# A change to a kernel

A Trainium2 kernel in raw Bass for eight cores. Each change is traced through the code before it is run; then its result is given, and at the end why.

## The inputs

From the reference program:

~~~python
kernel_name = 'mk_seq_preln_d1_jaxref_1024_16c090'
def setup_inputs(seed: int = 0):
    np.random.seed(seed)
    _w = jnp.asarray
    def _L0_attn_setup():
        import jax, jax.numpy as jnp
        import numpy as np
        HEADS = 16
        def fenwick_mask(T):
            m = np.zeros((T, T), dtype=bool)
            for i in range(T):
                j = i + 1
                while j <= T:
                    m[i, j - 1] = True
                    j += j & -j
                step = 1
                while i - step >= 0:
                    m[i, i - step] = True
                    step *= 2
            m &= np.tril(np.ones((T, T), dtype=bool))
            return jnp.asarray(m)
        key = jax.random.key(seed)
        ks = jax.random.split(key, 4)
        B, T, C = (2, 2048, 1024)
        x = jax.random.normal(ks[0], (B, T, C), dtype=jnp.float32)
        W_qkv = jax.random.normal(ks[1], (C, 3 * C), dtype=jnp.float32) * C ** (-0.5)
        b_qkv = jnp.zeros((3 * C,), dtype=jnp.float32)
        W_proj = jax.random.normal(ks[2], (C, C), dtype=jnp.float32) * C ** (-0.5)
        b_proj = jnp.zeros((C,), dtype=jnp.float32)
        return {'x': x, 'W_qkv': W_qkv, 'b_qkv': b_qkv, 'W_proj': W_proj, 'b_proj': b_proj}
    _L0_attn_in = _L0_attn_setup()
    def _L0_ffn_setup():
        import jax, jax.numpy as jnp
        import numpy as np
        D_MODEL = 1024
        M = 64
        INNER = 16
        key = jax.random.key(seed)
        ks = jax.random.split(key, 9)
        def init(k, shape, fan_in):
            bound = 1.0 / np.sqrt(fan_in)
            return jax.random.uniform(k, shape, jnp.float32, -bound, bound)
        x = jax.random.normal(ks[0], (16, 4096, D_MODEL), dtype=jnp.float32)
        Win = init(ks[1], (D_MODEL, M), D_MODEL)
        bin_ = init(ks[2], (M,), D_MODEL)
        W1 = init(ks[3], (M, INNER), 1)
        b1 = init(ks[4], (M, INNER), 1)
        W2 = init(ks[5], (M, INNER), INNER)
        b2 = init(ks[6], (M,), INNER)
        Wout = init(ks[7], (M, D_MODEL), M)
        bout = init(ks[8], (D_MODEL,), M)
        return {'x': x, 'Win': Win, 'bin_': bin_, 'W1': W1, 'b1': b1, 'W2': W2, 'b2': b2, 'Wout': Wout, 'bout': bout}
    _L0_ffn_in = _L0_ffn_setup()
    _d = {
        "L0_attn_x": _L0_attn_in["x"],
        "L0_attn_W_qkv": _L0_attn_in["W_qkv"],
        "L0_attn_b_qkv": _L0_attn_in["b_qkv"],
        "L0_attn_W_proj": _L0_attn_in["W_proj"],
        "L0_attn_b_proj": _L0_attn_in["b_proj"],
        "L0_ffn_Win": _L0_ffn_in["Win"],
        "L0_ffn_bin_": _L0_ffn_in["bin_"],
        "L0_ffn_W1": _L0_ffn_in["W1"],
        "L0_ffn_b1": _L0_ffn_in["b1"],
        "L0_ffn_W2": _L0_ffn_in["W2"],
        "L0_ffn_b2": _L0_ffn_in["b2"],
        "L0_ffn_Wout": _L0_ffn_in["Wout"],
        "L0_ffn_bout": _L0_ffn_in["bout"],
    }
    _x0 = _d["L0_attn_x"]
    _d["L0_attn_x"] = jax.random.normal(jax.random.fold_in(jax.random.key(seed), 1), (16, 2048, 1024), dtype=_x0.dtype)
    del _x0
    return _d
~~~

## The kernel

This version passes the check below. Parts that the changes do not touch are left out, as marked.

~~~python
import contextlib
import numpy as np
import concourse.bass as bass
import concourse.mybir as mybir
from concourse.bass_utils import run_bass_kernel_spmd
F32 = mybir.dt.float32
BF16 = mybir.dt.bfloat16
AF = mybir.ActivationFunctionType
OP = mybir.AluOpType
T, CH, BPC, NCORE = 2048, 256, 2, 8
C, H = 1024, 16
TPC = CH // 128
NCH = T // CH
NDC = C // 128
NIDX = BPC * NCH
NTL = NIDX * TPC
SLOT = 66
VA_W = H * SLOT
HPB = 6
RING = 5
XR = 4
FAR = (1024, 512, 256)
FAR0 = HPB * SLOT
NEG, KEEP = 0.0, 3.0e38
WARM = 32
# ... lines 26 to 38 left out
def qg_of(t):
    return t % (NCH * TPC)
def far_of(t):
    return [o for o in FAR if qg_of(t) * 128 >= o]
FARS = [sum(len(far_of(u)) for u in range(t)) for t in range(NTL + 1)]
FART = [sum(len(far_of(u)) > 0 for u in range(t)) for t in range(NTL + 1)]
FARD = [sum(len(far_of(u)) > 1 for u in range(min(t, NTL - 3))) for t in range(NTL + 1)]
FARV = [sum(len(far_of(u)) + (len(far_of(u)) == 3) for u in range(t)) for t in range(NTL + 1)]
# ... lines 47 to 64 left out
JOBS = pool_jobs()
JOBNO = {j: k for k, j in enumerate(JOBS)}
def build_program():
    nc = bass.Bass("TRN2", target_bir_lowering=False)
    def din(name, shape):
        return nc.dram_tensor(name, shape, F32, kind="ExternalInput").ap()
# ... lines 71 to 80 left out
    d_y = nc.dram_tensor("y", [BPC, T, C], F32, kind="ExternalOutput").ap()
    st = contextlib.ExitStack()
    def sbt(n, w, dt, p=128):
        return st.enter_context(nc.sbuf_tensor(n, [p, w], dt))
    def sem(n):
        return st.enter_context(nc.semaphore("m_" + n))
    def view(t, off, *dims):
        return bass.AP(t, off, [[t.shape[1], 128], *[list(d) for d in dims]])
    with st:
# ... lines 90 to 128 left out
        po = st.enter_context(nc.psum_tensor("p_o", [128, 3 * 512], F32))
        psc = [st.enter_context(nc.psum_tensor(f"p_sc{k}", [128, 512], F32)) for k in range(2)]
        pool3 = [st.enter_context(nc.psum_tensor(f"p_job{k}", [128, 512], F32)) for k in range(3)]
# ... lines 132 to 140 left out
        m_x1, m_q, m_k, m_v = sem("x1"), sem("q"), sem("k"), sem("v")
        m_sc, m_pv, m_fs, m_fa = sem("scores"), sem("pv"), sem("far_scores"), sem("far_added")
        m_pj, m_bp = sem("proj"), sem("bproj_mm")
        m_wi, m_w2, m_wo = sem("win"), sem("w2"), sem("wout")
        m_lv1, m_rs1, m_lv2, m_rs2 = sem("ln1_log"), sem("ln1_rstd"), sem("ln2_log"), sem("ln2_rstd")
        m_x1e, m_qe, m_ve = sem("xT_copied"), sem("q_copied"), sem("v_copied")
        m_exp, m_fx = sem("exp"), sem("far_exp")
        m_wie, m_h, m_w2e = sem("s_copied"), sem("hidden"), sem("g_copied")
        m_const, m_w2x, m_bvt, m_bpd = sem("const"), sem("w2_expanded"), sem("bv_columns"), sem("bproj_summed")
        m_bs1, m_mv1, m_n1 = sem("ln1_bn"), sem("ln1_mv"), sem("ln1_norm")
        m_bs2, m_mv2, m_n2 = sem("ln2_bn"), sem("ln2_mv"), sem("ln2_norm")
        m_ke, m_pad, m_e = sem("k_copied"), sem("q_padded"), sem("far_qk")
        m_qz = [sem(f"q_padded_in{i}") for i in range(TPC)]
        m_fd = sem("far_sets_added")
        m_mask, m_rc, m_on = sem("masked"), sem("o_recip"), sem("o_norm")
        m_r1, m_r2 = sem("resid1"), sem("resid2")
        m_ltr, m_lta, m_ltd, m_hd = sem("last_tr"), sem("last_act"), sem("last_dve"), sem("hidden_dve")
        m_xb, m_fv = sem("x_bias"), sem("far_values")
        nc.const_aps.register(F32, -8.0, cst[:, 0:1])
        nc.const_aps.register(F32, 1e-5, cst[:, 1:2])
        nc.const_aps.register(F32, 0.0, cst[:, 2:3])
        def x_tile(c, i):
            o = ((c % XR) * TPC + i) * C
            return xbuf[:, o:o + C]
        def x_half(t, g):
            o = ((t // TPC % XR) * TPC + t % TPC) * C + g * 512
            return xbuf[:, o:o + 512]
        def vslot(t):
            return (t % (RING * TPC)) * VA_W
        def far_set(t, j, w0, w):
            if t < NTL - 3 or t % 2 == 0:
                return tmp[:, j * VA_W + w0:j * VA_W + w0 + w]
            return (bpb[:, :].bitcast(BF16), xn1, xT)[j][:, w0:w0 + w]
        def kcol(dc, t):
            return dc * RING * CH + (t % (RING * TPC)) * 128
        def copied(job):
            k, c, j = job
            if k in ("Q", "K"):
                return (m_qe if k == "Q" else m_ke), 8 * c + 2 * j + 2
            if k == "PJ":
                return m_r1, 4 * c + j + 1
            if k == "BP":
                return m_bpd, j + 1
            s, per = {"X1": (m_x1e, 2), "V": (m_ve, 4), "WI": (m_wie, 1),
                      "W2": (m_w2e, 1), "WO": (m_r2, 4)}[k]
            return s, per * c + j + 1
        def bank_of(k, c, j):
            return pool3[JOBNO[(k, c, j)] % 3]
# ... lines 189 to 191 left out
            def dram(d, c, i):
                r = (c % NCH) * CH + i * 128
                return d[c // NCH, r:r + 128, :]
            def load_x(c, i):
                if c >= XR:
                    sp.wait_ge(m_dy[c % XR][i], 16 * (c // XR))
                sp.dma_start(x_tile(c, i), dram(d_x, c, i)).then_inc(m_dx[c % XR][i], 16)
            def store_y(c, i):
                sp.wait_ge(m_r2, 4 * c + 2 * i + 2)
                sp.dma_start(dram(d_y, c, i), x_tile(c, i)).then_inc(m_dy[c % XR][i], 16)
# ... lines 202 to 213 left out
            def x1_t(c, i):
                sp.wait_ge(m_n1, 2 * c + i + 1)
                if i == 0:
                    sp.wait_ge(m_v, 4 * (c - 1))
                sp.dma_start_transpose(view(xT, (c % 2) * NDC * CH + i * 128, (CH, NDC), (1, 128)),
                                       xn1[:, i * C:(i + 1) * C]).then_inc(m_x1t[i], 16)
            def x2_t(c, i):
                sp.wait_ge(m_n2, 2 * c + i + 1)
                if c:
                    sp.wait_ge(m_wi, c)
                else:
                    sp.wait_ge(m_bp, 2)
                sp.dma_start_transpose(view(xT2, i * 128, (CH, NDC), (1, 128)),
                                       xn2[:, i * C:(i + 1) * C]).then_inc(m_x2t[i], 16)
            def o_t(t):
                sp.wait_ge(m_on, t + 1)
                if t:
                    sp.wait_ge(m_pj, 2 * t)
                sp.dma_start_transpose(view(oT, 0, (128, NDC), (1, 128)), obuf[:, 0:C]).then_inc(m_ott, 16)
            def pad_q(c, i):
                z0 = i * NDC * 256
                sp.wait_ge(m_qe, 8 * c + 8)
                sp.wait_ge(m_sc, 8 * (TPC * (c - 1) + i + 1))
                for k in range(2):
                    p = slice(64 * k, 64 * k + 64)
                    dst = qZ[p, z0:z0 + NDC * 256].rearrange("p (d z q) -> p d z q", d=NDC, z=2)[:, :, k, :]
                    src = qT[p, :].rearrange("p (d i q) -> p d i q", d=NDC, i=TPC)[:, :, i, :]
                    sp.dma_start(dst, src).then_inc(m_qz[i], 16)
# ... lines 242 to 283 left out
        def _(pool):
            def by_dc(d, lo, hi):
                return d.rearrange("(n p) c -> p n c", p=128)[:, :, lo:hi]
            def into(t, wd, lo, hi):
                return t[:, :].rearrange("p (n c) -> p n c", c=wd)[:, :, lo:hi]
# ... lines 289 to 297 left out
            def add_bias(c, i):
                pool.wait_ge(m_n1, 2 * c + i + 1)
                for g in range(4):
                    xq = x_half(TPC * c + i, g // 2)[:, (g % 2) * 256:(g % 2) * 256 + 256]
                    pool.tensor_add(xq, xq, bpb[:, g * 256:(g + 1) * 256]).then_inc(m_xb)
            def far_values(t):
                offs = far_of(t)
                for j, o in enumerate(offs):
                    if j == 0:
# ... lines 307 to 317 left out
                    for g in range(4):
                        w0 = g * 4 * SLOT
                        pool.tensor_mul(far_set(t, j, w0, 4 * SLOT), vaug[:, v0 + w0:v0 + w0 + 4 * SLOT],
                                        view(sct, (t % TPC) * 48 + j * 16 + 4 * g, (1, 4), (0, SLOT))).then_inc(m_fv)
                if len(offs) == 3:
                    for g in range(4):
                        w0 = g * 4 * SLOT
                        if g == 0 and t < NTL - 3:
                            pool.wait_ge(m_fd, FARD[t + 1])
                        pool.wait_ge(m_fv, 4 * FARV[t] + 9 + g)
                        pool.tensor_add(far_set(t, 0, w0, 4 * SLOT), far_set(t, 0, w0, 4 * SLOT),
                                        far_set(t, 2, w0, 4 * SLOT)).then_inc(m_fv)
            pool.wait_ge(m_bpd, 2)
            for i in range(TPC):
# ... lines 332 to 342 left out
        def _(dve):
            def ln1_stats(c, i):
                dve.wait_ge(m_dx[c % XR][i], 16 * (c // XR + 1))
                for g in range(2):
                    dve.bn_stats(bs1[:, 12 * i + 6 * g:12 * i + 6 * g + 6],
                                 x_half(TPC * c + i, g)).then_inc(m_bs1)
                dve.wait_ge(m_bs1, 4 * c + 2 * i + 2)
                dve.bn_aggr(mv1[:, 2 * i:2 * i + 2], bs1[:, 12 * i:12 * i + 12]).then_inc(m_mv1)
            def ln1_norm(c, i):
                dve.wait_ge(m_rs1, c + 1)
                if c in (1, 2):
                    dve.wait_ge(m_x1, 2 * (c - 1) + i + 1)
                if c > 2:
                    dve.wait_ge(m_x1t[i], 16 * (c - 2))
                dve.tensor_scalar(xn1[:, i * C:(i + 1) * C], x_tile(c, i), mv1[:, 2 * i:2 * i + 1],
                                  rs1[:, i:i + 1], OP.subtract, OP.mult).then_inc(m_n1)
            def pad_first(i):
                z0 = i * NDC * 256
                dve.wait_ge(m_qe, 8)
                for k in range(2):
                    p = slice(64 * k, 64 * k + 64)
                    dst = qZ[p, z0:z0 + NDC * 256].rearrange("p (d z q) -> p d z q", d=NDC, z=2)[:, :, k, :]
                    src = qT[p, :].rearrange("p (d i q) -> p d i q", d=NDC, i=TPC)[:, :, i, :]
                    op = dve.tensor_copy(dst, src)
                op.then_inc(m_pad)
            def far_sum(t):
                if FARD[t + 1] == FARD[t]:
                    return
                dve.wait_ge(m_fv, 4 * FARV[t] + 8)
                dve.tensor_tensor(far_set(t, 0, 0, VA_W), far_set(t, 0, 0, VA_W), far_set(t, 1, 0, VA_W),
                                  OP.add).then_inc(m_fd)
            def far_qk(t, j):
                offs = far_of(t)
                if j >= len(offs):
                    return
                e, u = FARS[t] + j, t - offs[j] // 128
                dve.wait_ge(m_qe, 8 * (t // TPC) + 8)
                dve.wait_ge(m_ke, 8 * (u // TPC) + 8)
                if e >= 3:
                    dve.wait_ge(m_fs, e - 2)
                dve.tensor_mul(view(ebuf, (e % 3) * C, (128, NDC), (1, 128)),
                               view(qT, (t % TPC) * 128, (CH, NDC), (1, 128)),
                               view(kT, kcol(0, u), (RING * CH, NDC), (1, 128))).then_inc(m_e)
            def mask_p(s):
                w = 512 if qg_of(s // 8) else 256
                p0 = (s % 4) * 512
                dve.wait_ge(m_exp, s + 1)
                dve.tensor_tensor(pm[:, p0:p0 + w], pm[:, p0:p0 + w], mask[:, 0:w], OP.min).then_inc(m_mask)
            def o_norm(t):
                dve.wait_ge(m_pv, 8 * t + 8)
                if far_of(t):
                    dve.wait_ge(m_fa, FART[t + 1])
                dve.reciprocal(view(rec, 0, (6, 3), (1, 6)), view(po, 64, (512, 3), (SLOT, 6))).then_inc(m_rc)
                dve.wait_ge(m_rc, t + 1)
                if t:
                    dve.wait_ge(m_ott, 16 * t)
                dve.tensor_tensor(view(obuf, 0, (384, 3), (64, 6), (1, 64)),
                                  view(po, 0, (512, 3), (SLOT, 6), (1, 64)),
                                  view(rec, 0, (6, 3), (1, 6), (0, 64)), OP.mult).then_inc(m_on)
            def resid1(t, g):
                c, i = t // TPC, t % TPC
                if g == 0:
                    dve.wait_ge(m_xb, 4 * t + 4)
                dve.wait_ge(m_pj, 2 * t + g + 1)
                dve.tensor_tensor(x_half(t, g), bank_of("PJ", c, 2 * i + g)[:, :], x_half(t, g),
                                  OP.add).then_inc(m_r1)
                dve.wait_ge(m_r1, 2 * t + g + 1)
                dve.bn_stats(bs2[:, 12 * i + 6 * g:12 * i + 6 * g + 6], x_half(t, g)).then_inc(m_bs2)
                if g == 1:
                    dve.wait_ge(m_bs2, 2 * t + 2)
                    dve.bn_aggr(mv2[:, 2 * i:2 * i + 2], bs2[:, 12 * i:12 * i + 12]).then_inc(m_mv2)
            def ln2_norm(t):
                c, i = t // TPC, t % TPC
                dve.wait_ge(m_rs2, t + 1)
                if c:
                    dve.wait_ge(m_x2t[i], 16 * c)
                dve.tensor_scalar(xn2[:, i * C:(i + 1) * C], x_tile(c, i), mv2[:, 2 * i:2 * i + 1],
                                  rs2[:, i:i + 1], OP.subtract, OP.mult).then_inc(m_n2)
            def resid2(c, j):
                dve.wait_ge(m_wo, 4 * c + j + 1)
                h = x_half(TPC * c + j // 2, j % 2)
                dve.tensor_tensor(h, bank_of("WO", c, j)[:, :], h, OP.add).then_inc(m_r2)
            dve.memset(cst[:, 0:1], -8.0)
            dve.memset(cst[:, 1:2], 1e-5)
            dve.memset(cst[:, 2:3], 0.0).then_inc(m_const)
            for c in range(1):
                for i in range(TPC):
                    ln1_stats(c, i)
                for i in range(TPC):
                    ln1_norm(c, i)
            dve.memset(qZ[:, :], 0.0)
            dve.memset(view(vaug, 64, (SLOT, RING * TPC * H), (1, 1)), 1.0)
            dve.memset(view(vaug, 65, (SLOT, RING * TPC * H), (1, 1)), 0.0)
            dve.memset(view(po, 1024 + 4 * SLOT, (1, 2 * SLOT)), 1.0)
            dve.memset(bo[:, :], 0.0)
            dve.memset(gaug[64:65, :], 1.0).then_inc(m_const)
            dve.wait_ge(m_const, 2)
            dve.memset(bo[0:64, 0:1], 1.0)
            dve.memset(bo[64:128, 1:2], 1.0).then_inc(m_const)
            for i in range(TPC):
                ln1_stats(1, i)
            for i in range(TPC):
                ln1_norm(1, i)
            dve.wait_ge(m_col, 16)
            dve.tensor_copy(view(xT2, 0, (128, NDC), (1, 128)), view(col, BV, (1, NDC), (0, 128))).then_inc(m_bvt)
            pad_first(0)
            pad_first(1)
            dve.wait_ge(m_mk, 16)
            for n in range(NIDX - 1):
                nxt, ahead = n + 1 < NIDX, n + 2 < NIDX
                prev, prev2 = n >= 1, n >= 2
                for s in range(16):
                    if s == 2 and prev:
                        o_norm(TPC * n - 1)
                    if s == 10:
                        o_norm(TPC * n)
                    mask_p(16 * n + s)
                    if s == 0 and prev:
                        ln2_norm(TPC * (n - 1))
                    if s == 3 and n == 0:
                        dve.wait_ge(m_eye, 16)
                        for ic in range(8):
                            w2 = dve.tensor_scalar(w2exp[:, ic * 128:(ic + 1) * 128], eye[:, :],
                                                   col[:, W2C + ic:W2C + ic + 1], None, OP.mult)
                        w2.then_inc(m_w2x)
                    if s == 1 and prev2:
                        resid2(n - 2, 0)
                        resid2(n - 2, 1)
                    if s in (2, 3) and prev2:
                        resid2(n - 2, s)
                    if s == 4:
                        far_sum(TPC * n)
                    if s in (5, 6) and prev:
                        resid1(TPC * n - 1, s - 5)
                    if s == 8 and prev:
                        ln2_norm(TPC * n - 1)
                    if s == 8:
                        far_qk(TPC * (n + 1), 0)
                    if s == 9:
                        far_qk(TPC * (n + 1), 1)
                        far_qk(TPC * (n + 1), 2)
                    if n == 0 and s in (6, 7):
                        ln1_stats(2, s - 6)
                    if n and s in (7, 10) and ahead:
                        ln1_stats(n + 2, (7, 10).index(s))
                    if n == 0 and s in (9, 10):
                        ln1_norm(2, s - 9)
                    if s == 10 and n == 0:
                        dve.wait_ge(m_sm, 16)
                        for g in range(2):
                            dve.wait_ge(m_bp, g + 1)
                            dve.tensor_tensor(bpb[:, g * 512:(g + 1) * 512], bank_of("BP", 0, g)[:, :],
                                              bpb[:, g * 512:(g + 1) * 512], OP.add).then_inc(m_bpd)
                    if s in (11, 12):
                        far_qk(TPC * (n + 1) + 1, s - 11)
                    if n and s in (12, 13) and ahead:
                        ln1_norm(n + 2, s - 12)
                    if s in (13, 14):
                        resid1(TPC * n, s - 13)
                    if s == 14:
                        far_qk(TPC * (n + 1) + 1, 2)
                    if s == 15:
                        far_sum(TPC * n + 1)
            def last_copy(k, dst):
                dve.wait_ge(m_ltr, 2 * k + 2)
                dve.tensor_copy(dst, psc[1][:, :].bitcast(BF16)[:, 0:512].rearrange("p (d q) -> p d q", d=4)).then_inc(m_ltd)
            z, t = NIDX - 1, NTL - 1
            S = 16 * z
            ln2_norm(t - 3)
            resid2(z - 2, 0)
            mask_p(S)
            o_norm(t - 2)
            for s in (1, 2):
                mask_p(S + s)
            resid2(z - 2, 1)
            for s in (3, 4):
                mask_p(S + s)
            resid2(z - 2, 2)
            for s in (5, 6):
                mask_p(S + s)
            resid2(z - 2, 3)
            for s in (7, 8, 9):
                mask_p(S + s)
            o_norm(t - 1)
            for s in (10, 11):
                mask_p(S + s)
            resid1(t - 2, 0)
            for s in (12, 13):
                mask_p(S + s)
            resid1(t - 2, 1)
            for s in (14, 15):
                mask_p(S + s)
            ln2_norm(t - 2)
            o_norm(t)
            resid1(t - 1, 0)
            last_copy(0, view(qT, 512, (128, 4), (1, 128)))
            resid1(t - 1, 1)
            ln2_norm(t - 1)
            resid1(t, 0)
            resid1(t, 1)
            resid2(z - 1, 0)
            ln2_norm(t)
            resid2(z - 1, 1)
            last_copy(1, view(xT2, 4 * CH + 128, (CH, 4), (1, 128)))
            resid2(z - 1, 2)
            resid2(z - 1, 3)
            resid2(z, 0)
            resid2(z, 1)
            dve.wait_ge(m_wie, z + 2)
            for ic in range(4, 8):
                dve.tensor_scalar(hid[:, ic * CH + 128:ic * CH + 256], sdup[:, 128:256], col[:, W1 + ic:W1 + ic + 1],
                                  col[:, B1 + ic:B1 + ic + 1], OP.mult, OP.add).then_inc(m_hd)
            for ic in range(4, 8):
                h = hid[:, ic * CH + 128:ic * CH + 256]
                dve.wait_ge(m_hd, ic - 3)
                dve.tensor_scalar(h, h, 0.0, None, OP.max).then_inc(m_hd)
            resid2(z, 2)
            resid2(z, 3)
        @block.scalar
        def _(act):
            def ln1_rstd(c):
                act.wait_ge(m_mv1, 2 * c + 2)
                act.activation(lv1[:, :], view(mv1, 1, (2, TPC)), AF.Ln, bias=1e-5, scale=1.0).then_inc(m_lv1)
                act.wait_ge(m_lv1, c + 1)
                act.activation(rs1[:, :], lv1[:, :], AF.Exp, bias=0.0, scale=-0.5).then_inc(m_rs1)
            def ln2_rstd(t):
                i = t % TPC
                act.wait_ge(m_mv2, t + 1)
                act.activation(lv2[:, i:i + 1], mv2[:, 2 * i + 1:2 * i + 2], AF.Ln, bias=1e-5,
                               scale=1.0).then_inc(m_lv2)
                act.wait_ge(m_lv2, t + 1)
                act.activation(rs2[:, i:i + 1], lv2[:, i:i + 1], AF.Exp, bias=0.0, scale=-0.5).then_inc(m_rs2)
            def as_bf16(b):
                return b[:, :].bitcast(BF16).rearrange("p (d q) -> p d q", d=NDC)
            def x1_copy(c, i):
                act.wait_ge(m_x1, 2 * c + i + 1)
                act.activation(view(xT, (c % 2) * NDC * CH + i * 128, (CH, NDC), (1, 128)),
                               as_bf16(bank_of("X1", c, i)), AF.Copy).then_inc(m_x1e)
            def q_copy(c, j):
                act.wait_ge(m_q, 4 * c + j + 1)
                if j == 0 and c:
                    act.wait_ge(m_pad, TPC)
                    if c > 1:
                        for i in range(TPC):
                            act.wait_ge(m_qz[i], 32 * (c - 1))
                    if FARS[TPC * c]:
                        act.wait_ge(m_e, FARS[TPC * c])
                for k in range(2):
                    d = 2 * j + k
                    act.activation(qT[:, d * CH:(d + 1) * CH], bank_of("Q", c, j)[:, k * CH:(k + 1) * CH],
                                   AF.Identity, bias=col[:, BQ + d:BQ + d + 1], scale=1.0).then_inc(m_qe)
            def k_copy(c, j):
                act.wait_ge(m_k, 4 * c + j + 1)
                for k in range(2):
                    d = 2 * j + k
                    k0 = kcol(d, TPC * c)
                    act.activation(kT[:, k0:k0 + CH], bank_of("K", c, j)[:, k * CH:(k + 1) * CH], AF.Identity,
                                   bias=col[:, BK + d:BK + d + 1], scale=1.0).then_inc(m_ke)
            def v_copy(c, j):
                i, g = j // 2, j % 2
                t = TPC * c + i
                act.wait_ge(m_v, 4 * c + j + 1)
                if c and FARV[t - TPC]:
                    act.wait_ge(m_fv, 4 * FARV[t - TPC])
                if c and len(far_of(t - TPC)) == 3:
                    act.wait_ge(m_fv, 4 * FARV[t - TPC] + 4)
                act.activation(view(vaug, vslot(t) + g * 8 * SLOT, (SLOT, 8), (1, 64)),
                               view(bank_of("V", c, j), 0, (64, 8), (1, 64)), AF.Copy).then_inc(m_ve)
            def exp_p(s):
                w = 512 if qg_of(s // 8) else 256
                act.wait_ge(m_sc, s + 1)
                if s >= 4:
                    act.wait_ge(m_pv, s - 3)
                act.activation(pm[:, (s % 4) * 512:(s % 4) * 512 + w], psc[s % 2][:, 0:w], AF.Exp,
                               bias=-8.0, scale=0.125).then_inc(m_exp)
            def far_exp(t):
                if not far_of(t):
                    return
                i, w = t % TPC, 16 * len(far_of(t))
                act.wait_ge(m_fs, FARS[t + 1])
                if FARV[t - 1]:
                    act.wait_ge(m_fv, 4 * FARV[t - 1])
                act.activation(sct[:, i * 48:i * 48 + w], po[:, 1024 + FAR0 + i * 48:1024 + FAR0 + i * 48 + w],
                               AF.Exp, bias=-8.0, scale=0.125).then_inc(m_fx)
            def s_copy(c):
                act.wait_ge(m_wi, c + 1)
                act.activation(sdup[:, :], bank_of("WI", c, 0)[:, 0:CH], AF.Identity, bias=col[:, BIN:BIN + 1],
                               scale=1.0).then_inc(m_wie)
            def hidden(c, ic):
                if ic == 0:
                    act.wait_ge(m_wie, c + 1)
                    if c:
                        act.wait_ge(m_w2, c)
                act.activation(hid[:, ic * CH:(ic + 1) * CH], sdup[:, :], AF.Relu, bias=col[:, B1 + ic:B1 + ic + 1],
                               scale=col[:, W1 + ic:W1 + ic + 1]).then_inc(m_h)
            def g_copy(c):
                act.wait_ge(m_w2, c + 1)
                if c:
                    act.wait_ge(m_wo, 4 * c)
                act.activation(gaug[0:64, :], bank_of("W2", c, 0)[0:64, 0:CH], AF.Identity,
                               bias=col[0:64, B2:B2 + 1], scale=1.0).then_inc(m_w2e)
            act.wait_ge(m_const, 1)
            act.wait_ge(m_col, 16)
            ln1_rstd(0)
            for i in range(TPC):
                x1_copy(0, i)
            ln1_rstd(1)
            for j in range(3):
                q_copy(0, j)
            for i in range(TPC):
                x1_copy(1, i)
            q_copy(0, 3)
            for j in range(4):
                q_copy(1, j)
            for j in range(4):
                k_copy(0, j)
            k_copy(1, 0)
            act.wait_ge(m_const, 3)
            for n in range(NIDX - 1):
                nxt, ahead, prev = n + 1 < NIDX, n + 2 < NIDX, n >= 1
                for s in range(16):
                    exp_p(16 * n + s)
                    if n == 0 and s == 1:
                        k_copy(1, 1)
                    if n == 0 and s == 2:
                        v_copy(0, 0)
                        v_copy(0, 1)
                        k_copy(1, 2)
                    if n == 0 and s == 4:
                        k_copy(1, 3)
                    if n == 0 and s in (5, 6):
                        v_copy(0, s - 3)
                    if n == 0 and s in (7, 8, 9):
                        v_copy(1, s - 7)
                    if n == 0 and s == 8:
                        ln1_rstd(2)
                    if s in (0, 1) and nxt and n:
                        k_copy(n + 1, s)
                    if s in (2, 3) and nxt and n:
                        q_copy(n + 1, s - 2)
                    if s == 7 and prev:
                        ln2_rstd(TPC * n - 1)
                    if s in (4, 7) and nxt and n:
                        q_copy(n + 1, 2 + (s == 7))
                    if s in (8, 9) and nxt and n:
                        k_copy(n + 1, s - 6)
                    if s == 10 and nxt and n:
                        v_copy(n + 1, 0)
                    if s == 11 and nxt:
                        far_exp(TPC * (n + 1))
                        if ahead and n:
                            ln1_rstd(n + 2)
                        if n:
                            v_copy(n + 1, 1)
                    if s == 12:
                        if nxt and n:
                            v_copy(n + 1, 2)
                        if prev:
                            s_copy(n - 1)
                    if s in (13, 14) and prev:
                        for ic in range(4 * s - 52, 4 * s - 48):
                            hidden(n - 1, ic)
                    if s == 15:
                        ln2_rstd(TPC * n)
                        if prev:
                            g_copy(n - 1)
                        far_exp(TPC * (n + 1) + 1)
                        if nxt:
                            v_copy(n + 1, 3)
            def last_copy(k, dst):
                act.wait_ge(m_ltr, 2 * k + 1)
                act.activation(dst, psc[0][:, :].bitcast(BF16)[:, 0:512].rearrange("p (d q) -> p d q", d=4),
                               AF.Copy).then_inc(m_lta)
            def s_tile(c, i):
                act.wait_ge(m_wi, c + i + 1)
                act.activation(sdup[:, i * 128:(i + 1) * 128], bank_of("WI", c, i)[:, 0:128], AF.Identity,
                               bias=col[:, BIN:BIN + 1], scale=1.0).then_inc(m_wie)
            def hidden_tile(c, i, ic0, ic1):
                act.wait_ge(m_wie, c + i + 1)
                for ic in range(ic0, ic1):
                    act.activation(hid[:, ic * CH + i * 128:ic * CH + (i + 1) * 128], sdup[:, i * 128:(i + 1) * 128],
                                   AF.Relu, bias=col[:, B1 + ic:B1 + ic + 1],
                                   scale=col[:, W1 + ic:W1 + ic + 1]).then_inc(m_h)
            def g_tile(c, i):
                act.wait_ge(m_w2, c + i + 1)
                act.activation(gaug[0:64, i * 128:(i + 1) * 128], bank_of("W2", c, i)[0:64, 0:128], AF.Identity,
                               bias=col[0:64, B2:B2 + 1], scale=1.0).then_inc(m_w2e)
            z, t = NIDX - 1, NTL - 1
            for s in range(16):
                exp_p(16 * z + s)
            ln2_rstd(t - 2)
            s_copy(z - 1)
            last_copy(0, view(qT, 0, (128, 4), (1, 128)))
            hidden(z - 1, 0)
            hidden(z - 1, 1)
            ln2_rstd(t - 1)
            for ic in range(2, 8):
                hidden(z - 1, ic)
            g_copy(z - 1)
            ln2_rstd(t)
            s_tile(z, 0)
            act.wait_ge(m_w2, z)
            hidden_tile(z, 0, 0, 4)
            last_copy(1, view(xT2, 128, (CH, 4), (1, 128)))
            hidden_tile(z, 0, 4, 8)
            s_tile(z, 1)
            act.wait_ge(m_wo, 4 * z)
            g_tile(z, 0)
            hidden_tile(z, 1, 0, 4)
            g_tile(z, 1)
        @block.tensor
        def _(pe):
            taken = []
            def take(k, c, j):
                no = len(taken)
                assert JOBS[no] == (k, c, j), (JOBS[no], k, c, j)
                if no >= 3:
                    pe.wait_ge(*copied(JOBS[no - 3]))
                taken.append((k, c, j))
                return pool3[no % 3]
            def transposes(b, src, o):
                for d in range(NDC):
                    t = pe.transpose(b[:, :].bitcast(BF16)[:, d * 128:(d + 1) * 128],
                                     src[:, o + d * 128:o + (d + 1) * 128], ident[:, :])
                return t
            def x1(c, i):
                b = take("X1", c, i)
                pe.wait_ge(m_n1, 2 * c + i + 1)
                transposes(b, xn1, i * C).then_inc(m_x1)
            def qk(kind, m_done, w0, c, j):
                b = take(kind, c, j)
                if j == 0:
                    if c < 2:
                        pe.wait_ge(m_x1e, 2 * c + 2)
                    else:
                        pe.wait_ge(m_x1t[0], 16 * (c - 1))
                        pe.wait_ge(m_x1t[1], 16 * (c - 1))
                for k in range(2):
                    for d in range(NDC):
                        w = d * 3 * C + w0 + (2 * j + k) * 128
                        x0 = ((c % 2) * NDC + d) * CH
                        t = pe.matmul(b[:, k * CH:(k + 1) * CH], wqkv[:, w:w + 128], xT[:, x0:x0 + CH],
                                      start=(k == 0 and d == 0), stop=(k == 1 and d == NDC - 1))
                t.then_inc(m_done)
            def q(c, j):
                qk("Q", m_q, 0, c, j)
            def k(c, j):
                qk("K", m_k, C, c, j)
            def v(c, j):
                i, g = j // 2, j % 2
                b = take("V", c, j)
                for d in range(NDC):
                    x0 = ((c % 2) * NDC + d) * CH + i * 128
                    w = d * 3 * C + 2 * C + g * 512
                    t = pe.matmul(b[:, :], xT[:, x0:x0 + 128], wqkv[:, w:w + 512], start=(d == 0),
                                  stop=(d == NDC - 1))
                t.then_inc(m_v)
            def scores(s):
                t, hp = s // 8, s % 8
                if hp == 0:
                    if t < TPC:
                        pe.wait_ge(m_pad, t + 1)
                    else:
                        pe.wait_ge(m_qz[t % TPC], 32 * (t // TPC))
                    pe.wait_ge(m_ke, 8 * (t // TPC) + 8)
                if s >= 2:
                    pe.wait_ge(m_exp, s - 1)
# ... lines 810 to 816 left out
            def pv(s):
# ... lines 818 to 826 left out
                for hh in range(2):
                    h = 2 * hp + hh
                    o0 = (h // HPB) * 512 + (h % HPB) * SLOT
                    for d in range(nd):
                        p0 = (s % 4) * 512 + d * 256 + hh * 128
                        v0 = vslot(t - d) + h * SLOT
                        m = pe.matmul(po[:, o0:o0 + SLOT], pm[:, p0:p0 + 128], vaug[:, v0:v0 + SLOT],
                                      start=(h % HPB == 0 and d == 0),
                                      stop=(not far_of(t) and (h % HPB == HPB - 1 or h == H - 1)
                                            and d == nd - 1))
                m.then_inc(m_pv)
            def far_scores(t):
                offs = far_of(t)
                for j in range(len(offs)):
                    if j == 0:
                        pe.wait_ge(m_on, 2 * (t // TPC) - 1)
                        if FART[t]:
                            pe.wait_ge(m_fx, FART[t])
                    e = FARS[t] + j
                    pe.wait_ge(m_e, e + 1)
                    for d in range(NDC):
                        o0 = 1024 + FAR0 + (t % TPC) * 48 + j * 16 + 2 * d
                        e0 = (e % 3) * C + d * 128
                        m = pe.matmul(po[:, o0:o0 + 2], ebuf[:, e0:e0 + 128], bo[:, :], start=True, stop=True)
                    m.then_inc(m_fs)
            def far_add(t):
                n = min(2 if t >= NTL - 3 else 1, len(far_of(t)))
                if not n:
                    return
                pe.wait_ge(m_fv, 4 * FARV[t + 1])
                if FARD[t + 1]:
                    pe.wait_ge(m_fd, FARD[t + 1])
# ... lines 859 to 864 left out
            def proj(t, g):
                b = take("PJ", t // TPC, 2 * (t % TPC) + g)
                if g == 0:
                    pe.wait_ge(m_ott, 16 * (t + 1))
                for d in range(NDC):
                    m = pe.matmul(b[:, :], oT[:, d * 128:(d + 1) * 128],
                                  wproj[:, d * C + g * 512:d * C + (g + 1) * 512], start=(d == 0),
                                  stop=(d == NDC - 1))
                m.then_inc(m_pj)
            def bproj(g):
                b = take("BP", 0, g)
                for d in range(NDC):
                    m = pe.matmul(b[:, :], xT2[:, d * 128:(d + 1) * 128],
                                  wproj[:, d * C + g * 512:d * C + (g + 1) * 512], start=(d == 0),
                                  stop=(d == NDC - 1))
                m.then_inc(m_bp)
            def w_in(c):
                b = take("WI", c, 0)
                pe.wait_ge(m_x2t[0], 16 * (c + 1))
                pe.wait_ge(m_x2t[1], 16 * (c + 1))
                for d in range(NDC):
                    m = pe.matmul(b[:, 0:CH], win[:, d * 128:(d + 1) * 128], xT2[:, d * CH:(d + 1) * CH],
                                  start=(d == 0), stop=(d == NDC - 1))
                m.then_inc(m_wi)
            def w_2(c):
                b = take("W2", c, 0)
                for ic in range(8):
                    pe.wait_ge(m_h, 8 * c + ic + 1)
                    m = pe.matmul(b[:, 0:CH], w2exp[:, ic * 128:(ic + 1) * 128], hid[:, ic * CH:(ic + 1) * CH],
                                  start=(ic == 0), stop=(ic == 7))
                m.then_inc(m_w2)
            def w_out(c, j):
                i, g = j // 2, j % 2
                b = take("WO", c, j)
                if j == 0:
                    pe.wait_ge(m_w2e, c + 1)
                pe.matmul(b[:, :], gaug[:, i * 128:(i + 1) * 128], wout[:, g * 512:(g + 1) * 512], start=True,
                          stop=True).then_inc(m_wo)
            pe.wait_ge(m_id, 16)
            for i in range(TPC):
                x1(0, i)
            pe.wait_ge(m_x1e, 2)
            for _ in range(WARM):
                pe.matmul(psc[1][:, :], ident[:, :], xT[:, 0:512], start=True, stop=True)
            pe.wait_ge(m_wq, 16)
            for j in range(3):
                q(0, j)
            for i in range(TPC):
                x1(1, i)
            q(0, 3)
            for j in range(4):
                q(1, j)
            pe.wait_ge(m_wk, 16)
            for j in range(4):
                k(0, j)
            k(1, 0)
            pe.wait_ge(m_const, 3)
            for n in range(NIDX - 1):
                nxt, prev, prev2 = n + 1 < NIDX, n >= 1, n >= 2
                for s in range(16):
                    S = 16 * n + s
                    scores(S)
                    if s not in (2, 10) and S >= 2:
                        pv(S - 2)
                    if s == 0:
                        if nxt and n:
                            k(n + 1, 0)
                        if prev2:
                            w_out(n - 2, 0)
                            w_out(n - 2, 1)
                    if s == 1:
                        if prev:
                            far_add(TPC * n - 1)
                        if nxt and n:
                            k(n + 1, 1)
                    if s in (2, 3):
                        if nxt and n:
                            q(n + 1, s - 2)
                        if prev2:
                            w_out(n - 2, s)
                    if n == 0 and s == 1:
                        k(1, 1)
                    if n == 0 and s == 2:
                        pe.wait_ge(m_wv, 16)
                        v(0, 0)
                        v(0, 1)
                        k(1, 2)
                    if n == 0 and s == 4:
                        k(1, 3)
                    if n == 0 and s in (5, 6):
                        v(0, s - 3)
                    if n == 0 and s in (7, 8, 9):
                        v(1, s - 7)
                    if s == 2:
                        pv(S - 2)
                    if s in (5, 6) and prev:
                        proj(TPC * n - 1, s - 5)
                    if s == 9:
                        far_add(TPC * n)
                    if s in (4, 7) and nxt and n:
                        q(n + 1, 2 + (s == 7))
                    if s in (8, 9) and nxt and n:
                        k(n + 1, s - 6)
                    if s == 10:
                        if n == 0:
                            pe.wait_ge(m_wp, 16)
                            pe.wait_ge(m_bvt, 1)
                            bproj(0)
                            bproj(1)
                        if nxt and n:
                            v(n + 1, 0)
                        pv(S - 2)
                    if s == 11:
                        if nxt:
                            far_scores(TPC * (n + 1))
                            if n:
                                v(n + 1, 1)
                    if s == 12:
                        if nxt and n:
                            v(n + 1, 2)
                        if prev:
                            if n == 1:
                                pe.wait_ge(m_wf, 16)
                            w_in(n - 1)
                    if s in (13, 14):
                        proj(TPC * n, s - 13)
                    if s == 15:
                        if prev:
                            if n == 1:
                                pe.wait_ge(m_w2x, 1)
                                pe.wait_ge(m_wu, 16)
                            w_2(n - 1)
                        far_scores(TPC * (n + 1) + 1)
                        if nxt:
                            v(n + 1, 3)
            def last_transposes(k, src, o):
                for h in range(2):
                    for d in range(4):
                        t = pe.transpose(psc[h][:, :].bitcast(BF16)[:, d * 128:(d + 1) * 128],
                                         src[:, o + (4 * h + d) * 128:o + (4 * h + d + 1) * 128], ident[:, :])
                    t.then_inc(m_ltr)
            def w_in_tile(c, i):
                b = take("WI", c, i)
                for d in range(NDC):
                    m = pe.matmul(b[:, 0:128], win[:, d * 128:(d + 1) * 128],
                                  xT2[:, d * CH + i * 128:d * CH + (i + 1) * 128], start=(d == 0),
                                  stop=(d == NDC - 1))
                m.then_inc(m_wi)
            def w_2_part(b, i, ic):
                h0 = ic * CH + i * 128
                return pe.matmul(b[:, 0:128], w2exp[:, ic * 128:(ic + 1) * 128], hid[:, h0:h0 + 128],
                                 start=(ic == 0), stop=(ic == 7))
            def w_out_half(c, j):
                i, g = j // 2, j % 2
                b = take("WO", c, j)
                pe.matmul(b[:, :], gaug[:, i * 128:(i + 1) * 128], wout[:, g * 512:(g + 1) * 512], start=True,
                          stop=True).then_inc(m_wo)
            def last_proj(g):
                b = take("PJ", z, 2 + g)
                for d in range(NDC):
                    if g == 0 and d == 0:
                        pe.wait_ge(m_lta, 1)
                    if g == 0 and d == 4:
                        pe.wait_ge(m_ltd, 1)
                    m = pe.matmul(b[:, :], qT[:, d * 128:(d + 1) * 128],
                                  wproj[:, d * C + g * 512:d * C + (g + 1) * 512], start=(d == 0),
                                  stop=(d == NDC - 1))
                m.then_inc(m_pj)
            def w_2_tile(c, i):
                b = take("W2", c, i)
                for ic in range(8):
                    if i == 0 or ic < 4:
                        pe.wait_ge(m_h, 8 * (c + i) + ic + 1)
                    else:
                        pe.wait_ge(m_hd, ic + 1)
                    m = w_2_part(b, i, ic)
                m.then_inc(m_w2)
            z, t = NIDX - 1, NTL - 1
            S = 16 * z
            scores(S)
            pv(S - 2)
            w_out(z - 2, 0)
            w_out(z - 2, 1)
            scores(S + 1)
            pv(S - 1)
            far_add(t - 2)
            scores(S + 2)
            w_out(z - 2, 2)
            scores(S + 3)
            for s in range(4):
                pv(S + s)
                scores(S + s + 4)
            w_out(z - 2, 3)
            pv(S + 4)
            scores(S + 8)
            pv(S + 5)
            scores(S + 9)
            pv(S + 6)
            pv(S + 7)
            scores(S + 10)
            far_add(t - 1)
            scores(S + 11)
            proj(t - 2, 0)
            scores(S + 12)
            pv(S + 8)
            pv(S + 9)
            scores(S + 13)
            proj(t - 2, 1)
            pv(S + 10)
            pv(S + 11)
            scores(S + 14)
            pv(S + 12)
            scores(S + 15)
            for s in range(13, 16):
                pv(S + s)
            far_add(t)
            proj(t - 1, 0)
            proj(t - 1, 1)
            w_in(z - 1)
            pe.wait_ge(m_exp, 8 * NTL)
            pe.wait_ge(m_on, t + 1)
            last_transposes(0, obuf, 0)
            last_proj(0)
            last_proj(1)
            w_2(z - 1)
            w_out(z - 1, 0)
            w_out(z - 1, 1)
            pe.wait_ge(m_x2t[0], 16 * (z + 1))
            w_in_tile(z, 0)
            pe.wait_ge(m_n2, t + 1)
            pe.wait_ge(m_lta, 1)
            pe.wait_ge(m_ltd, 1)
            last_transposes(1, xn2, C)
# ... lines 1098 to 1111 left out
def host_layout(inputs):
    def f32(name):
        return np.ascontiguousarray(inputs[name], dtype=np.float32)
    def cols(a):
        return a.reshape(-1, 128).T
    b_qkv = f32("L0_attn_b_qkv")
    W1, b1, W2 = f32("L0_ffn_W1"), f32("L0_ffn_b1"), f32("L0_ffn_W2")
    def pairs(a):
        return np.concatenate([a[:, 0::2], a[:, 1::2]], axis=0)
    bin2 = np.tile(f32("L0_ffn_bin_"), 2)[:, None]
    b22 = np.tile(f32("L0_ffn_b2"), 2)[:, None]
# ... lines 1123 to 1127 left out
    return {
# ... lines 1129 to 1136 left out
        "eye64x4": np.ascontiguousarray(np.tile(np.eye(64, dtype=np.float32), (2, 2))),
    }
def kernel(**inputs):
    nc = build_program()
    x = np.ascontiguousarray(inputs["L0_attn_x"], dtype=np.float32)
    base = host_layout(inputs)
    in_maps = []
    for core in range(NCORE):
        m = dict(base)
        m["x"] = np.ascontiguousarray(x[core * BPC:(core + 1) * BPC])
        in_maps.append(m)
    res = run_bass_kernel_spmd(nc, in_maps, core_ids=list(range(NCORE)))
    out = np.concatenate([r["y"] for r in res.results], axis=0)
    return np.ascontiguousarray(out.astype(np.float32))
~~~

## The check

Each version is built for the chip and then run in the instruction-level simulator with its race detector on. The run must end, and the outputs must be finite and agree with the reference within bounds. A version can fail by a data race, a semaphore race, a deadlock, NaN or inf, wrong values, a read of memory that it has not written, or a refusal by the build. The simulator fills memory that was never written with NaN and refuses most reads of bytes that still belong to an earlier tile.

## Change 1, to the kernel above

~~~diff
--- before.py
+++ after.py
@@ -493,15 +493,16 @@
                             dve.wait_ge(m_bp, g + 1)
                             dve.tensor_tensor(bpb[:, g * 512:(g + 1) * 512], bank_of("BP", 0, g)[:, :],
                                               bpb[:, g * 512:(g + 1) * 512], OP.add).then_inc(m_bpd)
-                    if s in (11, 12):
-                        far_qk(TPC * (n + 1) + 1, s - 11)
+                    if s == 11:
+                        far_qk(TPC * (n + 1) + 1, 0)
+                    if s == 12:
+                        far_qk(TPC * (n + 1) + 1, 1)
+                        far_qk(TPC * (n + 1) + 1, 2)
                     if n and s in (12, 13) and ahead:
                         ln1_norm(n + 2, s - 12)
                     if s in (13, 14):
                         resid1(TPC * n, s - 13)
                     if s == 14:
-                        far_qk(TPC * (n + 1) + 1, 2)
-                    if s == 15:
                         far_sum(TPC * n + 1)
             def last_copy(k, dst):
                 dve.wait_ge(m_ltr, 2 * k + 2)
@@ -621,7 +622,7 @@
                 i, w = t % TPC, 16 * len(far_of(t))
                 act.wait_ge(m_fs, FARS[t + 1])
                 if FARV[t - 1]:
-                    act.wait_ge(m_fv, 4 * FARV[t - 1])
+                    act.wait_ge(m_fv, 4 * (FARV[t - 2] + len(far_of(t - 2))))
                 act.activation(sct[:, i * 48:i * 48 + w], po[:, 1024 + FAR0 + i * 48:1024 + FAR0 + i * 48 + w],
                                AF.Exp, bias=-8.0, scale=0.125).then_inc(m_fx)
             def s_copy(c):
@@ -699,6 +700,8 @@
                             v_copy(n + 1, 2)
                         if prev:
                             s_copy(n - 1)
+                    if s == 14:
+                        far_exp(TPC * (n + 1) + 1)
                     if s in (13, 14) and prev:
                         for ic in range(4 * s - 52, 4 * s - 48):
                             hidden(n - 1, ic)
@@ -706,7 +709,6 @@
                         ln2_rstd(TPC * n)
                         if prev:
                             g_copy(n - 1)
-                        far_exp(TPC * (n + 1) + 1)
                         if nxt:
                             v_copy(n + 1, 3)
             def last_copy(k, dst):
@@ -986,6 +988,8 @@
                             if n == 1:
                                 pe.wait_ge(m_wf, 16)
                             w_in(n - 1)
+                    if s == 14:
+                        far_scores(TPC * (n + 1) + 1)
                     if s in (13, 14):
                         proj(TPC * n, s - 13)
                     if s == 15:
@@ -994,7 +998,6 @@
                                 pe.wait_ge(m_w2x, 1)
                                 pe.wait_ge(m_wu, 16)
                             w_2(n - 1)
-                        far_scores(TPC * (n + 1) + 1)
                         if nxt:
                             v(n + 1, 3)
             def last_transposes(k, src, o):
~~~

### Trace

1. The hunks in order.
   - DVE: `far_qk(TPC*(n+1)+1, 2)` moves from s=14 to s=12, and `far_sum(TPC*n+1)` from s=15 to s=14 (qT, kT, ebuf, tmp, m_e, m_fs, m_fv, m_fd).
   - `far_exp`: the m_fv target becomes `4 * (FARV[t-2] + len(far_of(t-2)))` (sct).
   - ACT: odd `far_exp` moves from s=15 to s=14, before hidden(n-1,4..7) (po bank 2, sct, m_fx).
   - PE: odd `far_scores` moves from s=15, after w_2, to s=14, before proj(2n,1) (po bank 2, m_fs).

2. far_qk. With t=2n+3, j=2 has e=FARS[t]+2 and waits m_fs >= FARS[t]. That is all of far_scores(2n+2), issued on PE at s=11. ebuf slot e%3 was last read by score e-3=FARS[t]-1, so the slot is free. m_qe 8(n+1)+8 comes from q_copy(n+1,3) at ACT s=7, and u is at most chunk n. The first trip, n=0, t=3, has one offset, so j=1 and j=2 return.

3. New m_fv target. far_values(t-2) issues 4·len multiplies, then 4 adds if len is 3. Middle trip t=23: far_of(21) has qg 5, offsets 512 and 256, len 2, so the target equals the old one. With len 3 the target drops only the 4 adds. Does any add read sct? The printed add reads `far_set(t, 0..)` and `far_set(t, 2..)` only; the multiplies read sct. GpSimd's queue is strict FIFO by the Trainium skill's PSUM page, and each core takes the next instruction after its own share, so a later add cannot complete before an earlier multiply. At t=18, far_of(16) is empty and the target is 4·FARV[16]=4·FARV[17]. t=4 gives 4·(0+1), as before.

4. po bank 2. far_scores uses start=True, which on the skill's PSUM page clears has_written for the whole bank in the written quadrants. Could it cut an open group? Bank 2 holds heads 12–15, so hp 6 and 7. Tile 2n issues those at s=8 and 9, then far_add(2n) at s=9; tile 2n+1 issues hp 6 in the next trip at s=0. At s=14 PE has issued pv(16n+12), hp=4, bank 1. The position lies inside the closed window.
   Readers: m_on >= 2n+1 puts o_norm(2n) before it, and m_fx >= FART[t] puts far_exp(2n+2) before it. The odd far_exp read against the next hp 6 rests on left-out pv lines; ACT now reaches that read earlier.

5. Deadlock. PE at s=14 needs m_e from DVE s=12, which needs exp_p(16n+12), far_scores(2n+2) and no proj(2n,1). ACT at s=14 needs that far_scores, plus the multiplies of far_values(2n+1). Do those need something later on ACT? The printed m_fd wait stands only before the adds, so far_sum(2n+1), behind mask_p(16n+14), is not required. The old target would have included the adds; the new one does not. add_bias(n+2) on Pool would need ln1_norm at DVE s=13, which needs exp_p(16n+13), already issued. far_sum at s=14 needs the first 8 multiplies, independent of mask_p(16n+15).
   far_values' opening waits are left out; nothing printed makes them reach a later ACT instruction.

6. Order lost by moving far_exp: formerly it followed ln2_rstd's predecessors only through hidden; now it no longer follows hidden(n-1,4..7).
   Correction: before the change the odd far_exp came after `ln2_rstd(TPC * n)`, hence after resid1(2n,1) and ln1_norm(n+2). That order is gone. At t=29 far_values writes xn1[0:1056], bpb and xT[0:1056]; ln1_norm(15) at n=13, s=12–13 writes xn1, and x1_t(15) reads it. Did the old order cover x1_t? No printed wait before old far_exp(29) reaches m_x1t 16·14, and v(14,3), reading xT half 0, was issued after far_scores(29). Since the old version passes, the left-out waits must cover both, and the x1_t completion implies ln1_norm. For t=31, far_add(29) is in the tail, after far_exp in both versions.

7. Other rings. k_copy(n+1,0) overwrites chunk n-4, read by far_qk(2n+1,0); ACT's earlier far_exp(2n+1) waits m_fs FARS[2n+2] and still precedes it. q_copy has its own m_e wait. v_copy(n+1,3) overwrites tile t-10, read by far_values(t-2) j=0; its own `4 * FARV[t - TPC] + 4` covers that.
   far_sum(29) and far_sum(31) return, since FARD stops at 29. No job is added to JOBS by far_scores.

8. Weighing. The riskiest access is far_exp's earlier overwrite of sct, closed by `4 * (FARV[t - 2] + len(far_of(t - 2)))`. What remains is the left-out opening of far_values at t=29 and 31. No printed line yields a failure; a pass is forecast.

Verdict before the run: it passes the check (chance of passing: 86 in 100).

### Result

The version passed the check.

## Why change 1 passed

A near version deadlocked:

~~~text
DeadlockException: Deadlock detected!
simulate(): machine quiescent with 5 timeline(s) still parked — deadlock:
  Core 0: DVE waits for ACT, ACT waits for PL, PL waits for DVE.
  Core 0: DVE is stuck at I-1794 (EventSemaphore, just before kernel.py:390): m_exp (Sem152) is 79 and must be >= 80. ACT I-3704 (Activation, kernel.py:617) would add 1, but comes 8 instructions after I-3696, where ACT is stuck; 176 more instructions would add to it.
[cut]
~~~

From that version to this one:

~~~diff
--- before.py
+++ after.py
@@ -503,5 +503,5 @@
                     if s in (13, 14):
                         resid1(TPC * n, s - 13)
-                    if s == 15:
+                    if s == 14:
                         far_sum(TPC * n + 1)
             def last_copy(k, dst):
@@ -623,5 +623,5 @@
                 act.wait_ge(m_fs, FARS[t + 1])
                 if FARV[t - 1]:
-                    act.wait_ge(m_fv, 4 * FARV[t - 1])
+                    act.wait_ge(m_fv, 4 * (FARV[t - 2] + len(far_of(t - 2))))
                 act.activation(sct[:, i * 48:i * 48 + w], po[:, 1024 + FAR0 + i * 48:1024 + FAR0 + i * 48 + w],
                                AF.Exp, bias=-8.0, scale=0.125).then_inc(m_fx)
~~~

The riskiest point is `far_exp` for odd tiles, now issued by ACT before `exp_p(16n+15)`.

The near version keeps `4 * FARV[t - 1]` and `if s == 15` for `far_sum`. Its message fits n=4: DVE waits for m_exp 80 in `mask_p(79)`, and ACT is stuck 8 instructions before the `exp_p(79)` activation. Counting back from that activation through two waits, four `hidden` activations and the `far_exp(11)` activation reaches `far_exp(11)`'s m_fv wait. Tile 9 has three far offsets, so the old target 4·FARV[10] = 72 includes Pool's four adds for it. The first add waits `pool.wait_ge(m_fd, FARD[t + 1])`, which needs `far_sum(9)`. DVE issues that after `mask_p(79)`, so ACT, Pool and DVE form the reported cycle.

Here the target is `4 * (FARV[t - 2] + len(far_of(t - 2)))` = 4·(14+3) = 68, which stops at tile 9's multiplies and leaves out its four adds. `far_sum(9)` also runs before `mask_p(79)`. By the printed code either change cuts the cycle; each alone is not run.

The smaller count still protects `sct`: only the multiplies read it, and the printed adds read `far_set` alone. The rule, from code and message: a wait must not need work that itself waits on a later instruction of the waiting engine.

On a chip. No chip run of this version is shown, and a pass in the simulator leaves that open.

The trace in hindsight. The forecast was right. Step 5 decided it, with "The old target would have included the adds; the new one does not"; step 3 showed that dropping them leaves `sct` protected. Step 5 treated the moved `far_sum` only as harmless and did not say that it also cuts the cycle.

Step 6 is false at first: "only through hidden"; the old odd `far_exp` came after `ln2_rstd(TPC * n)`, as its own correction says, with `g_copy(n - 1)` between them from n=1 on. Step 7 is false in "far_sum(31) return": the loop ends at n=14, so `far_sum(29)` is the last call.

Step 6's "the left-out waits must cover both" was a guess from the earlier pass, and step 4's hp 6 ordering rested on left-out `pv` lines. The pass reports no race there in the simulator.

To carry over. When a wait moves earlier on its engine, follow its full count through the producing engine's own waits, and check that none needs a later instruction of the waiting engine; if the count is lowered, confirm that the dropped increments belong to operations that do not read the overwritten buffer.
